# A change to a kernel

A Trainium2 kernel in Tile for eight cores. Each change is traced through the code before it is run; then its result is given, and at the end why.

## The reference

~~~python
import numpy as np
import jax
import jax.numpy as jnp
def _softmax(x, axis=-1):
    return jax.nn.softmax(x, axis=axis)
def _gelu(x):
    return jax.nn.gelu(x, approximate=True)
def _silu(x):
    return jax.nn.silu(x)
def _sigmoid(x):
    return jax.nn.sigmoid(x)
def _layernorm(x, axis=-1, eps=1e-05):
    m = jnp.mean(x, axis=axis, keepdims=True)
    v = jnp.var(x, axis=axis, keepdims=True)
    return (x - m) / jnp.sqrt(v + eps)
def _scatter_add(tgt, idx, src, axis=0):
    return tgt.at[idx].add(src)
def _segment_sum(src, seg, n):
    return jax.ops.segment_sum(src, seg, n)
kernel_name = 'mk_adj_resnorm_d1_adj_r2_c4870f'
def setup_float32(seed: int=0):
    np.random.seed(seed)
    _w = jnp.asarray
    def _rec_inputs():
        import jax
        import jax.numpy as jnp
        _gk = jax.random.key(0)
        x = -0.001547 + 1.001 * jax.random.normal(jax.random.fold_in(_gk, 1), (1354, 64), jnp.float32)
        _w = (1.0 + jnp.arange(1354, dtype=jnp.float32)) ** (-0.5)
        _w = _w / _w.mean()
        _pij = jnp.clip(0.0118168 * _w[:, None] * _w[None, :], 0.0, 1.0)
        _a = jax.random.uniform(jax.random.fold_in(_gk, 2), (1354, 1354)) < _pij
        _a = jnp.logical_or(_a, jnp.eye(1354, dtype=bool))
        _af = _a.astype(jnp.float32)
        _af = _af * jax.random.uniform(jax.random.fold_in(_gk, 3), (1354, 1354), jnp.float32, 0.05, 1)
        adj = _af
        return (x, adj)
    x, adj = _rec_inputs()
    def _L0_gnn_setup():
        import jax, jax.numpy as jnp
        import numpy as np
        def _laplacian(A):
            d = jnp.sum(A, axis=-1)
            dinv = 1.0 / jnp.sqrt(d)
            return A * dinv[:, None] * dinv[None, :]
        def _poly(A, theta):
            t = jax.nn.sigmoid(theta)
            N = A.shape[-1]
            P = jnp.eye(N, dtype=A.dtype)
            seg = P
            for i in range(theta.shape[0]):
                seg = seg @ A
                P = P + seg * t[i]
            return P
        key = jax.random.key(0)
        k1, k2, k3, k4 = jax.random.split(key, 4)
        N, DIN, DOUT, K_CHEB = (2048, 64, 64, 2)
        return {'x': jax.random.normal(k1, (N, DIN), dtype=jnp.float32), 'A': jax.random.uniform(k2, (N, N), dtype=jnp.float32), 'theta': jax.random.normal(k3, (K_CHEB,), dtype=jnp.float32), 'W': jax.random.normal(k4, (DOUT, DIN), dtype=jnp.float32) / np.float32(np.sqrt(DIN)), 'b': jnp.zeros((DOUT,), dtype=jnp.float32), 'k': 4}
    _L0_gnn_all = _L0_gnn_setup()
    _L0_gnn_in = {k: v for k, v in _L0_gnn_all.items() if k in ('theta', 'W', 'b')}
    del _L0_gnn_all
    return {'x': x, 'adj': adj, 'L0_gnn_theta': _L0_gnn_in['theta'], 'L0_gnn_W': _L0_gnn_in['W'], 'L0_gnn_b': _L0_gnn_in['b']}
def reference_float32(x, adj, L0_gnn_theta, L0_gnn_W, L0_gnn_b):
    import jax
    import jax.numpy as jnp
    def _L0_gnn_ref(x, A, theta, W, b, k):
        import jax, jax.numpy as jnp
        import numpy as np
        def _laplacian(A):
            d = jnp.sum(A, axis=-1)
            dinv = 1.0 / jnp.sqrt(d)
            return A * dinv[:, None] * dinv[None, :]
        def _poly(A, theta):
            t = jax.nn.sigmoid(theta)
            N = A.shape[-1]
            P = jnp.eye(N, dtype=A.dtype)
            seg = P
            for i in range(theta.shape[0]):
                seg = seg @ A
                P = P + seg * t[i]
            return P
        S = _laplacian(A)
        S = _poly(S, theta)
        S = _laplacian(S)
        rank = jnp.argsort(jnp.argsort(-S, axis=-1), axis=-1)
        mask = jnp.where(rank < k, jnp.float32(1.0), jnp.float32(0.0))
        S = S * mask
        x = S @ x
        return x @ W.T + b
    x = _layernorm(x + _L0_gnn_ref(x, adj, L0_gnn_theta, L0_gnn_W, L0_gnn_b, 4), axis=-1)
    return x
_drawn_inputs = setup_float32
def setup_float32(seed=0):
    import zlib
    import numpy as np
    out = dict(_drawn_inputs(seed))
    spreads = {'L0_gnn_b': (0.0, 0.1)}
    factors = {'L0_gnn_theta': 64.0}
    for name, (base, spread) in spreads.items():
        noise = np.random.default_rng([zlib.crc32(name.encode()), seed]).standard_normal(out[name].shape)
        drawn = base * np.exp(spread * noise) if base else spread * noise
        out[name] = jnp.asarray(drawn.astype(out[name].dtype))
    for name, factor in factors.items():
        out[name] = (out[name] * factor).astype(out[name].dtype)
    return out
def setup_inputs():
    return {k: jnp.asarray(v).astype(jnp.bfloat16) for k, v in setup_float32(0).items()}
def reference(**inputs):
    out = reference_float32(**{k: v.astype(jnp.float32) for k, v in inputs.items()})
    return jax.tree.map(lambda v: v.astype(jnp.bfloat16), out)
~~~

## The kernel

This version passes the check below.

~~~python
import numpy as np
import concourse.bass as bass
from concourse import mybir
BF = mybir.dt.bfloat16
F32 = mybir.dt.float32
ALU = mybir.AluOpType
ACTF = mybir.ActivationFunctionType
ET = mybir.EngineType
N = 1354
R = 176
NT = 11
NB = 11
HB = (80, 96)
HO = (0, 80)
def region(b, h):
    c, o = (b // 2, b % 2) if b < 6 else ((3, 0), (4, 0), (3, 1), (5, 0), (4, 1))[b - 6]
    return c, o * R + HO[h]
def col(t):
    return 2 * t if t < 5 else 2 * (t - 5) + 1
CH = [(0, 256), (256, 512), (512, 768), (768, 1024), (1024, 1280), (1280, N)]
def input_shard_spec():
    return {}
def kernel(tc, ins, outs):
    nc = tc.nc
    x, A, theta, W, bias, out = (
        ins["x"], ins["adj"], ins["L0_gnn_theta"], ins["L0_gnn_W"], ins["L0_gnn_b"], outs[0],
    )
    G8 = [list(range(8))]
    sync = mybir.DependencyInfo(mybir.DependencyClass.Sync, mybir.DependencyReason.DATA)
    tab = np.zeros((8, 128, 16), np.float32)
    for r in range(8):
        for m in range(16):
            tab[r, 16 * r + m, m] = 1.0
    tabd = nc.inline_tensor(tab.reshape(1024, 16), name="rank_rows")
    pid = nc.sync.partition_id()
    apid = nc.scalar.partition_id()
    with tc.sbuf_pool(name="sb", bufs=1) as sb, tc.psum_pool(name="ps", bufs=2) as pp, tc.psum_pool(name="pT", bufs=1) as pT:
        def ps(shape, dt=F32):
            return pp.tile(shape, dt, tag="ps", name="ps")
        def st(shape, dt, name):
            return sb.tile(shape, dt, name=name)
        Aa = st([128, NT, N], BF, "Aa")
        own = st([96, 2, 8 * R], BF, "own")
        ATf = st([128, NT * R + 32], BF, "ATf")
        Lf = st([128, NT * R + 32], BF, "Lf")
        AT = ATf[:, 0:NT * R].rearrange("p (t r) -> p t r", r=R)
        L = Lf[:, 0:NT * R].rearrange("p (t r) -> p t r", r=R)
        E = st([128, 16], F32, "E")
        Ed = st([128, 12, 16], F32, "Ed")
        junk = st([96, 2, N], BF, "junk")
        ident = st([128, 128], BF, "ident")
        idf = st([128, 128], F32, "idf")
        zz = st([128, 2 * R], BF, "zz")
        xj = st([128, 10, 64], BF, "xj")
        xl = st([74, 64], BF, "xl")
        xT = st([64, NB, 128], BF, "xT")
        cen = st([64, 64], BF, "cen")
        xW = st([128, NB, 64], BF, "xW")
        Wt = st([64, 64], BF, "Wt")
        WT = st([64, 64], BF, "WT")
        xo = st([96, 2, 64], BF, "xo")
        bb = st([96, 64], BF, "bb")
        xb = st([96, 2, 64], F32, "xb")
        xbm = st([96, 2], F32, "xbm")
        th = st([128, 2], BF, "th")
        tt = st([128, 2], F32, "tt")
        eps = st([96, 1], F32, "eps")
        warm = st([96, 1], F32, "warm")
        sg = [st([128, 2 * R], BF, f"sg{i}") for i in range(3)]
        Gh = [st([128, 2 * R + 32], BF, f"Gh{i}") for i in range(3)]
        xWh = st([128, 6, 64], BF, "xWh")
        xbc = st([96, 2, 64], F32, "xbc")
        sco = st([96, 2], F32, "sco")
        epb = st([96, 2], F32, "epb")
        W6 = (2 * R, 2 * R, 2 * R, 2 * R, 2 * R, R)
        Gt = [st([128, W6[i]], F32, f"G{i}") for i in range(6)]
        St = [st([128, W6[i] + 32], BF, f"S{i}") for i in range(6)]
        dk = st([128, 12], F32, "dk")
        sel = st([36, 12], BF, "sel")
        lk = st([128, 12], F32, "lk")
        rd = st([128, 12], F32, "rd")
        u0 = st([128, 12, 1], BF, "u0")
        yk = st([128, 12], F32, "yk")
        u1 = st([128, 12, 2], BF, "u1")
        yo = st([96, 2], F32, "yo")
        wo = st([96, 2], F32, "wo")
        res = st([96, 2, 64], BF, "res")
        every = st([88, 16, 64], BF, "every")
        dp = st([96, 2, 2], F32, "dp")
        dsum = st([96, 2], F32, "dsum")
        sdo = st([96, 2], F32, "sdo")
        sto = st([96, 2], F32, "sto")
        yt = st([96, 2], F32, "yt")
        co = st([96, 2], F32, "co")
        cj = st([128, 12], F32, "cj")
        e = st([128, 12], F32, "e")
        ic3 = st([128, 3, 12], BF, "ic3")
        icS = st([36, 128], BF, "icS")
        icT = st([36, 12, 128], BF, "icT")
        t8 = st([96, 2, 8], F32, "t8")
        top = st([96, 2, 13, 8], F32, "top")
        TT = st([128, 2, 3, 8, 32], F32, "TT")
        cand = st([128, 2, 3, 3, 8], F32, "cand")
        with tc.collective(replica_groups=G8, shared_outs=[dk[:], yk[:], cj[:], every[:]], sems=5) as cc, \
                tc.manual_schedule(engines={ET.PE, ET.Activation, ET.DVE, ET.SP, ET.Pool}):
            s_d, s_y, s_w, s_o, s_p = cc.sems
            nc.vector.memset(eps[:], 1e-5)
            nc.scalar.dma_start(out=th[:], in_=theta[:].partition_broadcast(128))
            nc.scalar.activation(warm[:], eps[:], ACTF.Sigmoid)
            def own_rows(dst, src, eng, pid, eng1, r1):
                v = src[0:1280, :].rearrange("(b m) j -> b m j", m=128)
                ra = nc.s_assert_within(pid * 16 + 1280 - ((pid + 3) >> 3) * 48, 0, 1344,
                                        skip_runtime_bounds_check_because="16 * rank + 1280, 48 less from rank 5 on")
                rb = nc.s_assert_within((pid & 3) * 16 + 1290, 0, 1348,
                                        skip_runtime_bounds_check_because="16 * (rank mod 4) + 1290")
                eng.dma_start(out=dst[0:80, 0], in_=v[0:5, bass.ds(pid * 16, 16), :])
                eng1.dma_start(out=dst[0:80, 1], in_=v[5:10, bass.ds(r1 * 16, 16), :])
                eng.dma_start(out=dst[80:90, 1], in_=src[bass.ds(ra, 10), :])
                eng.dma_start(out=dst[90:96, 1], in_=src[bass.ds(rb, 6), :])
            def load_rows(i, t0=0, t1=10, after=None):
                c0, c1 = CH[i]
                d = nc.sync.dma_start(out=Aa[:, t0:t1, c0:c1],
                                      in_=A[128 * t0:128 * t1, c0:c1].rearrange("(t p) j -> p t j", p=128))
                if after is not None:
                    tc.add_manual_dep(d.ins, after.ins.name, sync,
                                      reason="exchanges go ahead of the rows in the DMA queue")
            def load_last(i):
                c0, c1 = CH[i]
                nc.sync.dma_start(out=Aa[0:74, 10, c0:c1], in_=A[1280:N, c0:c1])
            own_rows(own[:, :, 0:N], A, nc.sync, pid, nc.scalar, apid)
            nc.sync.dma_start(out=xj[:], in_=x[0:1280, :].rearrange("(p b) f -> p b f", b=10))
            load_rows(0, 0, 7)
            nc.sync.dma_start(out=E[:], in_=tabd[bass.ds(pid * 128, 128), :])
            nc.gpsimd.memset(ident[:], 0.0)
            nc.gpsimd.affine_select(out=ident[:], in_=ident[:], compare_op=ALU.not_equal, fill=1.0, base=0,
                                    pattern=[[-1, 128]], channel_multiplier=1)
            nc.gpsimd.dma_start(out=xl[:], in_=x[1280:N, :])
            nc.gpsimd.dma_start(out=Wt[:], in_=W[:, :])
            nc.gpsimd.memset(cen[:], -1.0 / 64)
            nc.gpsimd.affine_select(out=cen[:], in_=cen[:], compare_op=ALU.not_equal, fill=1.0 - 1.0 / 64, base=0,
                                    pattern=[[-1, 64]], channel_multiplier=1)
            nc.gpsimd.memset(sel[:], 0.0)
            for z in range(3):
                nc.gpsimd.affine_select(out=sel[:], in_=sel[:], compare_op=ALU.not_equal, fill=1.0, base=-12 * z,
                                        pattern=[[-1, 12]], channel_multiplier=1)
            nc.vector.memset(zz[:], 0.0)
            nc.vector.memset(own[:, :, N:8 * R], 0.0)
            nc.vector.memset(Gt[4][:], 0.0)
            nc.vector.memset(Gt[5][:], 0.0)
            for i in range(6):
                nc.vector.memset(St[i][:, W6[i]:], 0.0)
            for i in range(3):
                nc.vector.memset(Gh[i][:, 2 * R:], 0.0)
            nc.vector.memset(xo[:], 0.0)
            nc.vector.memset(dp[:], 0.5)
            nc.vector.memset(ATf[:, NT * R:], 0.0)
            nc.vector.memset(Lf[:, NT * R:], 0.0)
            nc.vector.memset(top[:], 0.0)
            nc.vector.memset(t8[:], 0.0)
            nc.vector.tensor_copy(idf[:], ident[:])
            nc.scalar.activation(tt[:], th[:], ACTF.Sigmoid)
            nc.scalar.activation(warm[:], eps[:], ACTF.Abs_reciprocal_sqrt)
            Tf = [pT.tile([128, 512], F32, tag=f"T{i}", name="T") for i in range(6)]
            Tb = [v[:, 0:2 * R] for v in Tf]
            def pair(v):
                return v.rearrange("p (o r) -> p o r", r=R)
            def t_zero(c):
                nc.tensor.matmul(Tb[c][:], zz[:, 0:128], zz[:], start=True, stop=False, skip_group_check=True)
            for c in (0, 1, 2, 3, 4, 5, 0, 1, 2, 3, 4):
                t_zero(c)
            nc.gpsimd.dma_start(out=bb[:], in_=bias[:].partition_broadcast(96))
            gpid = nc.gpsimd.partition_id()
            def own_sum(h, k):
                m = HB[h]
                i = nc.vector.tensor_scalar(junk[0:m, h, 0:k], own[0:m, h, 0:k], 1.0, 0.0, ALU.mult, ALU.add,
                                            accum_out=dp[0:m, h, 0:1])
                nc.scalar.activation(junk[0:m, h, k:N], own[0:m, h, k:N], ACTF.Copy, accum_out=dp[0:m, h, 1:2])
                return i
            def own_t(h, pa, ts):
                m = HB[h]
                return [nc.tensor.transpose(pa[:, k, 0:m], own[0:m, h, 128 * t:128 * t + 128], ident[0:m, 0:m])
                        for k, t in enumerate(ts)]
            v0, v2, v3 = (Tb[c][:].bitcast(BF) for c in (0, 2, 3))
            pa0 = v3[:, 0:640].rearrange("p (t m) -> p t m", m=80)
            pa3 = v0[:, 0:240].rearrange("p (t m) -> p t m", m=80)
            pa2 = v0[:, 240:336].unsqueeze(1)
            px1 = v2[0:64, 0:256].rearrange("p (b n) -> p b n", n=128)
            pxl = v2[0:64, 256:330]
            own_sum(0, 900)
            own_t(0, pa0, range(8))
            own_t(0, pa3, range(8, 11))
            di = own_sum(1, 900)
            nc.vector.tensor_tensor(dsum[:], dp[:, :, 0], dp[:, :, 1], ALU.add)
            own_pat = "R (b s) f -> S (R s) (b f)"
            inc = cc.remote_dma_broadcast_einops(dk[:], dsum[:], remote_sem=s_d, repeat=own_pat, sizes={"s": 16, "b": 6})
            cc.wait_inc(s_d, inc, acquire=[dk[:]])
            pa1 = ps([128, 10, 96], BF)
            oi = own_t(1, pa1, range(10))
            own_t(1, pa2, [10])
            nc.vector.tensor_copy(AT[:, 8:, 0:80], pa3)
            nc.vector.tensor_copy(AT[:, 10, 80:R], pa2[:, 0, :])
            nc.vector.tensor_copy(AT[:, 0:8, 0:80], pa0)
            nc.scalar.copy(AT[:, 5:10, 80:R], pa1[:, 5:10])
            nc.vector.tensor_copy(AT[:, 0:5, 80:R], pa1[:, 0:5])
            load_rows(0, 7, 10, oi[4])
            load_last(0)
            load_rows(1, 0, 5)
            xTv = xT[:, 0:10, :].rearrange("d b p -> d (b p)").rearrange("d (p b) -> d b p", b=10)
            px0 = ps([64, 8, 128], BF)
            for b in range(8, 10):
                nc.tensor.transpose(px1[:, b - 8, :], xj[:, b, :], ident[:])
            nc.tensor.transpose(pxl, xl[:], ident[0:74, 0:74])
            nc.scalar.copy(xTv[:, 8:10], px1)
            nc.scalar.copy(xT[:, 10, 0:74], pxl)
            for b in range(8):
                nc.tensor.transpose(px0[:, b, :], xj[:, b, :], ident[:])
            t_zero(3)
            t_zero(2)
            def t_init(c):
                o, i = ((pair(Tb[c][:]), AT[:, 2 * c:2 * c + 2, :]) if c < 3 else
                        (pair(Tb[c][:]), AT[:, 6:9:2, :] if c == 3 else AT[:, 7:11:3, :]) if c < 5 else
                        (Tb[5][:, 0:R], AT[:, 9, :]))
                nc.scalar.activation(o, i, ACTF.Copy, scale=tt[:, 0:1])
            def t_diag(*bs):
                c, o = region(bs[0], 0)
                o += 16 * bs[0]
                k = col(bs[0])
                if len(bs) == 1:
                    v, d = Tb[c][:, o:o + 16], Ed[:, k, :]
                else:
                    v = Tf[c][:, o:o + 384].rearrange("p (o w) -> p o w", w=192)[:, :, 0:16]
                    d = Ed[:, k:col(bs[1]) + 1:col(bs[1]) - k, :]
                nc.vector.tensor_tensor(v, v, d, ALU.add)
            nc.scalar.activation(u0[:, :, 0], dk[:], ACTF.Abs_reciprocal_sqrt)
            nc.scalar.activation(sdo[:], dsum[:], ACTF.Abs_reciprocal_sqrt)
            nc.vector.reciprocal(rd[:], dk[:])
            nc.scalar.activation(lk[:], rd[:], ACTF.Copy, scale=tt[:, 1:2])
            def scale_rows(eng, t):
                k = slice(col(t), col(t) + 1)
                if eng is nc.scalar:
                    nc.scalar.activation(L[:, t, :], AT[:, t, :], ACTF.Copy, scale=lk[:, k])
                elif eng is nc.gpsimd:
                    eng.tensor_scalar(L[:, t, :], AT[:, t, :], lk[:, k], None, ALU.mult)
                elif t < 2:
                    return eng.tensor_scalar(L[:, t, :], AT[:, t, :], rd[:, k], tt[:, 1:2], ALU.mult, ALU.mult)
                else:
                    return eng.tensor_scalar(L[:, t, :], AT[:, t, :], lk[:, k], None, ALU.mult)
            li = [scale_rows(nc.vector, t) for t in (0, 1, 2, 3, 4, 6, 10)]
            scale_rows(nc.gpsimd, 9)
            scale_rows(nc.scalar, 5)
            def matvec(pv, m, v):
                for h in range(2):
                    for t in range(NT):
                        o = t * R + HO[h]
                        nc.tensor.matmul(pv[:, h], m[:, o:o + 128], v[:, col(t)],
                                         start=False, stop=(t == NT - 1), skip_group_check=True)
            py = Tb[5][:, R:R + 2].unsqueeze(2)
            matvec(py, ATf, u0)
            nc.scalar.copy(yo[:].unsqueeze(2), py[0:96])
            scale_rows(nc.scalar, 8)
            scale_rows(nc.scalar, 7)
            inc = cc.remote_dma_broadcast_einops(yk[:], yo[:], remote_sem=s_y, repeat=own_pat, sizes={"s": 16, "b": 6})
            cc.wait_inc(s_y, inc, acquire=[yk[:]])
            nc.gpsimd.tensor_tensor(Ed[:], E[:].unsqueeze(1).to_broadcast([128, 12, 16]),
                                    dk[:].unsqueeze(2).to_broadcast([128, 12, 16]), ALU.mult)
            own_rows(xo, x, nc.gpsimd, gpid, nc.gpsimd, gpid)
            nc.vector.tensor_copy(u1[:, :, 0], yk[:])
            nc.vector.tensor_tensor(u1[:, :, 1], yk[:], u1[:, :, 0], ALU.subtract)
            nc.vector.tensor_tensor(sdo[:], sdo[:], dsum[:], ALU.mult)
            nc.vector.tensor_scalar(sto[:], sdo[:], tt[0:96, 0:1], None, ALU.mult)
            for h in range(2):
                nc.vector.scalar_tensor_tensor(yt[:, h:h + 1], yo[:, h:h + 1], sto[:, h:h + 1], dsum[:, h:h + 1], ALU.mult, ALU.add)
            load_rows(1, 5, 10, li[0])
            load_last(1)
            load_rows(2, 0, 5)
            load_rows(2, 5, 10)
            for i in (2, 3, 4, 5):
                load_last(i)
            def block(b, ts=range(NT), h=None):
                n = 128 if b < 10 else 74
                c, o = region(b, h or 0)
                i0, i1 = (0, R) if h is None else (HO[h], HO[h] + HB[h])
                for t in ts:
                    k = 128 if t < 10 else 74
                    nc.tensor.matmul(Tb[c][0:n, o:o + i1 - i0], Aa[0:k, t, 128 * b:128 * b + n], L[0:k, t, i0:i1],
                                     start=(b == 0 and t == 0), stop=(t == NT - 1), skip_group_check=True)
            block(0, (0,))
            pw = ps([64, 64])
            nc.tensor.matmul(pw[:], Wt[:], cen[:], start=True, stop=True, skip_group_check=True)
            nc.scalar.copy(WT[:], pw[:])
            block(0, (1, 5, 2, 3, 9, 4, 8, 6, 10, 7))
            t_init(1)
            nc.scalar.copy(xTv[:, 0:8], px0[:])
            t_init(2)
            block(1, range(4))
            pz = Tb[5][:, R + 8:R + 12].rearrange("p (h z) -> p h z", z=2)
            matvec(pz, Lf, u1)
            block(1, range(4, NT))
            t_diag(2, 3)
            nc.vector.tensor_reduce(wo[:], pz[0:96], mybir.AxisListType.X, ALU.add)
            for h in range(2):
                nc.vector.scalar_tensor_tensor(wo[:, h:h + 1], wo[:, h:h + 1], sdo[:, h:h + 1], yt[:, h:h + 1],
                                               ALU.mult, ALU.add)
            ci = nc.scalar.activation(co[:], wo[:], ACTF.Abs_reciprocal_sqrt)
            inc = cc.remote_dma_broadcast_einops(cj[:], co[:], remote_sem=s_w, repeat=own_pat, sizes={"s": 16, "b": 6})
            cc.wait_inc(s_w, inc, acquire=[cj[:]])
            load_rows(3, 0, 5, ci)
            load_rows(3, 5, 10)
            load_rows(4, 0, 5)
            load_rows(4, 5, 10)
            load_rows(5)
            t_init(3)
            t_init(4)
            t_diag(4)
            t_diag(5)
            nc.vector.scalar_tensor_tensor(pair(Tb[0][:]), AT[:, 0:2, :], tt[:, 0:1], pair(Tb[0][:]), ALU.mult, ALU.add)
            t_diag(0, 1)
            block(2)
            block(3)
            nc.vector.reciprocal(e[:], cj[:])
            nc.vector.tensor_scalar(e[:], e[:], -0.5, None, ALU.mult)
            nc.vector.tensor_copy(ic3[:, 0], e[:])
            nc.vector.tensor_copy(ic3[:, 2], e[:])
            nc.vector.tensor_tensor(ic3[:, 1], e[:], ic3[:, 0], ALU.subtract)
            t_init(5)
            for b in (6, 7, 8, 10, 9):
                t_diag(b)
            def xw(g):
                bs = range(0, 6) if g == 0 else range(6, NB)
                px = ps([128, 6, 64], F32)
                for b in bs:
                    n = 128 if b < 10 else 74
                    nc.tensor.matmul(px[0:n, b - bs[0], :], xT[:, b, 0:n], WT[:], start=True, stop=True,
                                     skip_group_check=True)
                if g == 0:
                    nc.scalar.activation(xWh[:], px[:], ACTF.Copy, scale=0.5)
                else:
                    nc.scalar.copy(xW[:, 6:10, :], px[:, 0:4])
                    nc.scalar.copy(xW[0:74, 10, :], px[0:74, 4])
            def icvec():
                pi = ps([36, 128], BF)
                nc.tensor.transpose(pi[:], ic3[:].rearrange("p z c -> p (z c)"), ident[:])
                nc.scalar.copy(icS[:], pi[:])
            def evac(b, h=None):
                c, o = region(b, h or 0)
                n = 128 if b < 10 else 74
                w = R if h is None else HB[h]
                nc.scalar.activation(Gt[c][0:n, o:o + w], Tb[c][0:n, o:o + w], ACTF.Copy, scale=cj[0:n, col(b):col(b) + 1])
            F, Z = 1, 0
            def to_rows(dst, b, h):
                c, o = region(b, h)
                n = 128 if b < 10 else 74
                nc.tensor.transpose(dst, Gt[c][0:n, o:o + HB[h]], idf[0:n, 0:n])
            def squares(c):
                for h in range(2):
                    nc.vector.transpose(TT[:, h, :, 2 * c:2 * c + 2, :].rearrange("p c k b -> p k c b"),
                                        pair(Gt[c][:])[:, :, HO[h]:HO[h] + 96].rearrange("p k (c b) -> p k c b", b=32))
            def square(b):
                for h in (F, Z):
                    c, o = region(b, h)
                    nc.vector.transpose(TT[:, h, :, b, :], Gt[c][:, o:o + 96].rearrange("p (c b) -> p c b", b=32))
            def square_max(p):
                k0, k1 = ((0, 4), (4, 6), (6, 8))[p]
                for k in range(3):
                    for h in (F, Z):
                        nc.vector.max(cand[:, h, k, p, :], TT[:, h, k, k0:k1, :].rearrange("p k b -> p (k b)"))
            def gather_max():
                for k in range(3):
                    for q in range(4):
                        cp = nc.gpsimd.tensor_copy if k == 0 or q == 0 else nc.scalar.copy if k == 2 and q < 3 else nc.vector.tensor_copy
                        cp(top[32 * k:32 * k + 32, :, 3 * q:3 * q + 3, :], cand[32 * q:32 * q + 32, :, k])
            def centre_own(part):
                p = nc.gpsimd
                if part:
                    p.tensor_scalar(xbm[:], xbm[:], 1.0 / 64, None, ALU.mult)
                    p.tensor_tensor(xb[:], xb[:], xbm[:].unsqueeze(2).to_broadcast([96, 2, 64]), ALU.subtract)
                    p.tensor_tensor(xbc[:], xb[:], sco[:].unsqueeze(2).to_broadcast([96, 2, 64]), ALU.mult)
                    return
                p.tensor_tensor(xb[:], xo[:], bb[:].unsqueeze(1).to_broadcast([96, 2, 64]), ALU.add)
                nc.vector.tensor_reduce(xbm[:], xb[:], mybir.AxisListType.X, ALU.add)
                p.tensor_tensor(sco[:], wo[:], co[:], ALU.mult)
                p.tensor_scalar(epb[:], wo[:], 1e-5, None, ALU.mult)
            def keep_warm(k):
                for c in range(k):
                    nc.tensor.matmul(Tb[c % 4][:], zz[:, 0:128], zz[:], start=False, stop=False, skip_group_check=True)
            def icmask(k0, k1):
                nc.gpsimd.tensor_tensor(icT[:, k0:k1], icS[:].unsqueeze(1).to_broadcast([36, k1 - k0, 128]),
                                        sel[:, k0:k1].unsqueeze(2).to_broadcast([36, k1 - k0, 128]), ALU.mult)
            for b in range(4):
                evac(b)
            block(4)
            xw(0)
            squares(0)
            squares(1)
            square_max(0)
            centre_own(0)
            nc.scalar.copy(Gh[0][:, 0:2 * R], Gt[0][:])
            nc.scalar.copy(Gh[1][:, 0:2 * R], Gt[1][:])
            block(5)
            evac(4)
            evac(5)
            icvec()
            xw(1)
            icmask(0, 6)
            centre_own(1)
            squares(2)
            square_max(1)
            block(6)
            evac(6)
            square(6)
            block(7)
            evac(7)
            square(7)
            square_max(2)
            pr = [None, None]
            pr[F] = Tb[5][:, R + 64:R + 128]
            def aggregate(b, src, xs, h, last):
                n = 128 if b < 10 else 74
                c, o = region(b, h)
                m = 128 if h == 0 or src is Gh else HB[h]
                nc.tensor.matmul(pr[h][0:m, :], src[c][0:n, o:o + m], xs[0:n, b, :],
                                 start=False, stop=last, skip_group_check=True)
            def early(h):
                m = HB[h]
                nc.tensor.matmul(pr[h], idf[0:m, :], xbc[0:m, h, :], start=(h == Z), stop=False, skip_group_check=True)
                for b in range(6):
                    aggregate(b, Gh, xWh, h, False)
            def pm_rows(h):
                n = 128
                c, o = region(8, h)
                v = Tf[h][0:HB[h], 2 * R:2 * R + 128]
                nc.tensor.matmul(v, Gt[c][0:n, o:o + HB[h]], idf[:], start=False, stop=True, is_transpose=True,
                                 skip_group_check=True)
                return v
            def top_last(h):
                nc.vector.max(top[0:HB[h], h, 12, :], pm[h])
            def top_rows(h):
                nc.vector.max(pn[h][0:HB[h], 202:210], top[0:HB[h], h].rearrange("p c e -> p (c e)"))
            def top_final(h):
                nc.vector.max(t8[0:HB[h], h, :], pn[h][0:HB[h], :])
            pm, pn = [None, None], [None, None]
            block(8, h=F)
            evac(8, F)
            block(9, h=F)
            evac(9, F)
            block(10, h=F)
            evac(10, F)
            pm[F] = pm_rows(F)
            top_last(F)
            gather_max()
            icmask(6, 12)
            pn[F] = ps([96, 210])
            to_rows(pn[F][0:HB[F], 0:128], 9, F)
            block(8, h=Z)
            evac(8, Z)
            nc.scalar.copy(Gh[2][:, 0:2 * R], Gt[2][:])
            to_rows(pn[F][0:HB[F], 128:202], 10, F)
            top_rows(F)
            top_final(F)
            block(9, h=Z)
            evac(9, Z)
            pm[Z] = pm_rows(Z)
            block(10, h=Z)
            evac(10, Z)
            pn[Z] = ps([96, 210])
            to_rows(pn[Z][0:HB[Z], 0:128], 9, Z)
            th3 = st([96, 2, 36], BF, "th3")
            thv = st([96, 2], F32, "thv")
            thT = st([36, R], BF, "thT")
            pt = [None, None]
            sq = st([96, 2, 64], F32, "sq")
            vs = st([96, 2], F32, "vs")
            rs = st([96, 2], F32, "rs")
            def threshold(h, between=None):
                m = HB[h]
                nc.vector.tensor_tensor(th3[0:m, h, 0:24], t8[0:m, h, 3:4].to_broadcast([m, 24]),
                                        t8[0:m, h, 4:5].to_broadcast([m, 24]), ALU.add)
                nc.vector.tensor_tensor(thv[0:m, h:h + 1], t8[0:m, h, 3:4], t8[0:m, h, 4:5], ALU.add)
                if between is not None:
                    between()
                nc.vector.tensor_tensor(th3[0:m, h, 24:36], thv[0:m, h:h + 1].to_broadcast([m, 12]), th3[0:m, h, 0:12],
                                        ALU.subtract)
            def threshold_row(h):
                pt[h] = ps([36, 96], BF)
                nc.tensor.transpose(pt[h][:, 0:HB[h]], th3[0:HB[h], h, :], ident[0:HB[h], 0:HB[h]])
            def threshold_copy(h):
                nc.scalar.copy(thT[:, HO[h]:HO[h] + HB[h]], pt[h][:, 0:HB[h]])
            def compare(h, bs):
                for b in bs:
                    c, o = region(b, h)
                    n = 128 if b < 10 else 74
                    nc.tensor.matmul(Tb[c][0:n, o:o + HB[h]], icT[:, col(b), 0:n], thT[:, HO[h]:HO[h] + HB[h]],
                                     start=False, stop=True, skip_group_check=True)
            def half(v, c, h):
                if c < 5:
                    return pair(v[c][:, 0:2 * R])[:, :, HO[h]:HO[h] + HB[h]]
                return v[c][:, HO[h]:HO[h] + HB[h]]
            def direct(c, h):
                nc.vector.scalar_tensor_tensor(half(St, c, h), half(Tb, c, h), 0.0, half(Gt, c, h), ALU.is_ge, ALU.mult)
            def sign(c, h):
                nc.scalar.activation(half(sg, c, h), half(Tb, c, h), ACTF.Sign)
            def signed(eng, c, h):
                eng.tensor_tensor(half(St, c, h), half(sg, c, h), half(Gh, c, h), ALU.mult)
            def late(h, bs, last=True):
                for b in bs:
                    aggregate(b, St, xWh if b < 6 else xW, h, last and b == bs[-1])
            def normalise(h):
                m = HB[h]
                nc.scalar.activation(sq[0:m, h, :], pr[h][0:m], ACTF.Square, accum_out=vs[0:m, h:h + 1])
                nc.scalar.activation(rs[0:m, h:h + 1], vs[0:m, h:h + 1], ACTF.Abs_reciprocal_sqrt, bias=epb[0:m, h:h + 1],
                                     scale=1.0 / 64)
                if h == F:
                    nc.vector.tensor_scalar(res[0:m, h, :], pr[h][0:m], rs[0:m, h:h + 1], None, ALU.mult)
                else:
                    nc.scalar.activation(res[0:m, h, :], pr[h][0:m], ACTF.Copy, scale=rs[0:m, h:h + 1])
            threshold(F)
            top_last(Z)
            top_rows(Z)
            threshold_row(F)
            threshold_copy(F)
            early(F)
            to_rows(pn[Z][0:HB[Z], 128:202], 10, Z)
            top_final(Z)
            threshold(Z)
            compare(F, (0, 1, 2, 3, 4, 5, 6, 8, 9, 7, 10))
            sign(0, F)
            signed(nc.gpsimd, 0, F)
            sign(1, F)
            direct(3, F)
            sign(2, F)
            direct(5, F)
            direct(4, F)
            signed(nc.vector, 1, F)
            signed(nc.vector, 2, F)
            threshold_row(Z)
            threshold_copy(Z)
            pr[Z] = ps([128, 64])
            early(Z)
            compare(Z, (7, 10, 0, 1, 6, 8, 2, 3, 9, 4, 5))
            sign(0, Z)
            signed(nc.gpsimd, 0, Z)
            direct(4, Z)
            sign(1, Z)
            direct(3, Z)
            sign(2, Z)
            direct(5, Z)
            signed(nc.vector, 1, Z)
            signed(nc.vector, 2, Z)
            late(F, (6, 8, 9, 7, 10, 2, 3, 0, 1, 4, 5))
            normalise(F)
            late(Z, (7, 10, 6, 8, 9, 2, 3, 0, 1, 4, 5))
            normalise(Z)
            incs = [None, None]
            for h in (F, Z):
                m = HB[h]
                incs[h] = cc.remote_dma_broadcast_einops(every[40 * h:40 * h + m // 2], res[0:m, h, :], remote_sem=(s_o, s_p)[h],
                                                         repeat="R (b s) f -> S (b R) s f", sizes={"s": 16, "b": m // 16})
            ov = out[0:1344, :].rearrange("(p r) f -> p (r f)", r=16)
            ev = every[:].rearrange("p s f -> p (s f)")
            cc.wait_inc(s_p, incs[1], acquire=[every[40:88]])
            nc.sync.dma_start(out=ov[40:84], in_=ev[40:84])
            nc.gpsimd.dma_start(out=out[1344:N, :].rearrange("r f -> (r f)").unsqueeze(0), in_=ev[84:85, 0:640])
            cc.wait_inc(s_o, incs[0], acquire=[every[0:40]])
            nc.sync.dma_start(out=ov[0:40], in_=ev[0:40])
~~~

## The check

Each version is built for the chip and then run in the instruction-level simulator with its race detector on. The run must end, and the outputs must be finite and agree with the reference within bounds. A version can fail by a data race, a semaphore race, a deadlock, NaN or inf, wrong values, a read of memory that it has not written, or a refusal by the build. The simulator fills memory that was never written with NaN and refuses most reads of bytes that still belong to an earlier tile. Tile gives a tile its slot at its first write; tiles of one tag take their slots in the order in which the code first writes them, while other ready work may be reordered; a deadlock over slots is found when the kernel is built. The race detector takes semaphore waits and drains, with what follows from them, as order. Queue order serves between TensorE's matmuls and transposes, except in the row-tile case below; on another engine it does not order a compute instruction's write after an earlier compute instruction's read, whatever the distance. It also counts as data races, when nothing orders them, two engines on one PSUM bank and 32-partition quadrant, reads included; two matmuls from different row tiles of one tiling mode into one bank and quadrant; and two Pool instructions in which different Q7 cores both read or both write the same 16 partitions, the cores being counted from each operand's start partition. A wait on an engine's compute instruction covers its earlier compute instructions. Most reads of SBUF or PSUM bytes last written under another tensor's name are refused, padding included.

## Change 1, to the kernel above

~~~diff
--- before.py
+++ after.py
@@ -124,9 +124,12 @@
                 if after is not None:
                     tc.add_manual_dep(d.ins, after.ins.name, sync,
                                       reason="exchanges go ahead of the rows in the DMA queue")
-            def load_last(i):
+            def load_last(i, after=None):
                 c0, c1 = CH[i]
-                nc.sync.dma_start(out=Aa[0:74, 10, c0:c1], in_=A[1280:N, c0:c1])
+                d = nc.sync.dma_start(out=Aa[0:74, 10, c0:c1], in_=A[1280:N, c0:c1])
+                if after is not None:
+                    tc.add_manual_dep(d.ins, after.ins.name, sync,
+                                      reason="exchanges go ahead of the rows in the DMA queue")
             own_rows(own[:, :, 0:N], A, nc.sync, pid, nc.scalar, apid)
             nc.sync.dma_start(out=xj[:], in_=x[0:1280, :].rearrange("(p b) f -> p b f", b=10))
             load_rows(0, 0, 7)
@@ -263,7 +266,6 @@
             cc.wait_inc(s_y, inc, acquire=[yk[:]])
             nc.gpsimd.tensor_tensor(Ed[:], E[:].unsqueeze(1).to_broadcast([128, 12, 16]),
                                     dk[:].unsqueeze(2).to_broadcast([128, 12, 16]), ALU.mult)
-            own_rows(xo, x, nc.gpsimd, gpid, nc.gpsimd, gpid)
             nc.vector.tensor_copy(u1[:, :, 0], yk[:])
             nc.vector.tensor_tensor(u1[:, :, 1], yk[:], u1[:, :, 0], ALU.subtract)
             nc.vector.tensor_tensor(sdo[:], sdo[:], dsum[:], ALU.mult)
@@ -274,8 +276,7 @@
             load_last(1)
             load_rows(2, 0, 5)
             load_rows(2, 5, 10)
-            for i in (2, 3, 4, 5):
-                load_last(i)
+            load_last(2)
             def block(b, ts=range(NT), h=None):
                 n = 128 if b < 10 else 74
                 c, o = region(b, h or 0)
@@ -299,16 +300,20 @@
             t_diag(2, 3)
             nc.vector.tensor_reduce(wo[:], pz[0:96], mybir.AxisListType.X, ALU.add)
             for h in range(2):
-                nc.vector.scalar_tensor_tensor(wo[:, h:h + 1], wo[:, h:h + 1], sdo[:, h:h + 1], yt[:, h:h + 1],
+                wi = nc.vector.scalar_tensor_tensor(wo[:, h:h + 1], wo[:, h:h + 1], sdo[:, h:h + 1], yt[:, h:h + 1],
                                                ALU.mult, ALU.add)
             ci = nc.scalar.activation(co[:], wo[:], ACTF.Abs_reciprocal_sqrt)
             inc = cc.remote_dma_broadcast_einops(cj[:], co[:], remote_sem=s_w, repeat=own_pat, sizes={"s": 16, "b": 6})
+            own_rows(xo, x, nc.gpsimd, gpid, nc.gpsimd, gpid)
             cc.wait_inc(s_w, inc, acquire=[cj[:]])
-            load_rows(3, 0, 5, ci)
+            load_rows(3, 0, 5, wi)
             load_rows(3, 5, 10)
+            load_last(3)
             load_rows(4, 0, 5)
             load_rows(4, 5, 10)
+            load_last(4)
             load_rows(5)
+            load_last(5)
             t_init(3)
             t_init(4)
             t_diag(4)
@@ -355,20 +360,21 @@
                 for h in range(2):
                     nc.vector.transpose(TT[:, h, :, 2 * c:2 * c + 2, :].rearrange("p c k b -> p k c b"),
                                         pair(Gt[c][:])[:, :, HO[h]:HO[h] + 96].rearrange("p k (c b) -> p k c b", b=32))
-            def square(b):
-                for h in (F, Z):
+            def square(b, hs=(1, 0)):
+                for h in hs:
                     c, o = region(b, h)
                     nc.vector.transpose(TT[:, h, :, b, :], Gt[c][:, o:o + 96].rearrange("p (c b) -> p c b", b=32))
-            def square_max(p):
+            def square_max(p, hs=(1, 0)):
                 k0, k1 = ((0, 4), (4, 6), (6, 8))[p]
                 for k in range(3):
-                    for h in (F, Z):
+                    for h in hs:
                         nc.vector.max(cand[:, h, k, p, :], TT[:, h, k, k0:k1, :].rearrange("p k b -> p (k b)"))
-            def gather_max():
-                for k in range(3):
+            def gather_max(h):
+                P, V, C = nc.gpsimd.tensor_copy, nc.vector.tensor_copy, nc.scalar.copy
+                for k, cps in enumerate(((P, P, P, P), (C, C, C, V), (V, V, V, V)) if h == F else
+                                        ((P, P, P, P), (V, V, V, V), (V, V, V, V))):
                     for q in range(4):
-                        cp = nc.gpsimd.tensor_copy if k == 0 or q == 0 else nc.scalar.copy if k == 2 and q < 3 else nc.vector.tensor_copy
-                        cp(top[32 * k:32 * k + 32, :, 3 * q:3 * q + 3, :], cand[32 * q:32 * q + 32, :, k])
+                        cps[q](top[32 * k:32 * k + 32, h, 3 * q:3 * q + 3, :], cand[32 * q:32 * q + 32, h, k])
             def centre_own(part):
                 p = nc.gpsimd
                 if part:
@@ -377,7 +383,6 @@
                     p.tensor_tensor(xbc[:], xb[:], sco[:].unsqueeze(2).to_broadcast([96, 2, 64]), ALU.mult)
                     return
                 p.tensor_tensor(xb[:], xo[:], bb[:].unsqueeze(1).to_broadcast([96, 2, 64]), ALU.add)
-                nc.vector.tensor_reduce(xbm[:], xb[:], mybir.AxisListType.X, ALU.add)
                 p.tensor_tensor(sco[:], wo[:], co[:], ALU.mult)
                 p.tensor_scalar(epb[:], wo[:], 1e-5, None, ALU.mult)
             def keep_warm(k):
@@ -393,7 +398,6 @@
             squares(0)
             squares(1)
             square_max(0)
-            centre_own(0)
             nc.scalar.copy(Gh[0][:, 0:2 * R], Gt[0][:])
             nc.scalar.copy(Gh[1][:, 0:2 * R], Gt[1][:])
             block(5)
@@ -401,8 +405,8 @@
             evac(5)
             icvec()
             xw(1)
-            icmask(0, 6)
-            centre_own(1)
+            icmask(0, 9)
+            centre_own(0)
             squares(2)
             square_max(1)
             block(6)
@@ -410,21 +414,20 @@
             square(6)
             block(7)
             evac(7)
-            square(7)
-            square_max(2)
+            square(7, (F,))
+            square_max(2, (F,))
             pr = [None, None]
-            pr[F] = Tb[5][:, R + 64:R + 128]
-            def aggregate(b, src, xs, h, last):
+            def aggregate(b, src, xs, h, last, first=False):
                 n = 128 if b < 10 else 74
                 c, o = region(b, h)
                 m = 128 if h == 0 or src is Gh else HB[h]
                 nc.tensor.matmul(pr[h][0:m, :], src[c][0:n, o:o + m], xs[0:n, b, :],
-                                 start=False, stop=last, skip_group_check=True)
+                                 start=first, stop=last, skip_group_check=True)
             def early(h):
                 m = HB[h]
-                nc.tensor.matmul(pr[h], idf[0:m, :], xbc[0:m, h, :], start=(h == Z), stop=False, skip_group_check=True)
                 for b in range(6):
-                    aggregate(b, Gh, xWh, h, False)
+                    aggregate(b, Gh, xWh, h, False, b == 0)
+                nc.tensor.matmul(pr[h], idf[0:m, :], xbc[0:m, h, :], start=False, stop=False, skip_group_check=True)
             def pm_rows(h):
                 n = 128
                 c, o = region(8, h)
@@ -443,27 +446,20 @@
             evac(8, F)
             block(9, h=F)
             evac(9, F)
+            gather_max(F)
             block(10, h=F)
             evac(10, F)
             pm[F] = pm_rows(F)
             top_last(F)
-            gather_max()
-            icmask(6, 12)
             pn[F] = ps([96, 210])
             to_rows(pn[F][0:HB[F], 0:128], 9, F)
-            block(8, h=Z)
+            top_rows(F)
+            block(8, range(0, 3), h=Z)
+            to_rows(pn[F][0:HB[F], 128:202], 10, F)
+            square(7, (Z,))
+            top_final(F)
+            block(8, range(3, NT), h=Z)
             evac(8, Z)
-            nc.scalar.copy(Gh[2][:, 0:2 * R], Gt[2][:])
-            to_rows(pn[F][0:HB[F], 128:202], 10, F)
-            top_rows(F)
-            top_final(F)
-            block(9, h=Z)
-            evac(9, Z)
-            pm[Z] = pm_rows(Z)
-            block(10, h=Z)
-            evac(10, Z)
-            pn[Z] = ps([96, 210])
-            to_rows(pn[Z][0:HB[Z], 0:128], 9, Z)
             th3 = st([96, 2, 36], BF, "th3")
             thv = st([96, 2], F32, "thv")
             thT = st([36, R], BF, "thT")
@@ -481,8 +477,9 @@
                 nc.vector.tensor_tensor(th3[0:m, h, 24:36], thv[0:m, h:h + 1].to_broadcast([m, 12]), th3[0:m, h, 0:12],
                                         ALU.subtract)
             def threshold_row(h):
-                pt[h] = ps([36, 96], BF)
-                nc.tensor.transpose(pt[h][:, 0:HB[h]], th3[0:HB[h], h, :], ident[0:HB[h], 0:HB[h]])
+                pt[h] = Tf[2 if h == F else 3][0:36, 2 * R:2 * R + HB[h]]
+                nc.tensor.matmul(pt[h], th3[0:HB[h], h, :], ident[0:HB[h], 0:HB[h]], start=False, stop=True,
+                                 skip_group_check=True)
             def threshold_copy(h):
                 nc.scalar.copy(thT[:, HO[h]:HO[h] + HB[h]], pt[h][:, 0:HB[h]])
             def compare(h, bs):
@@ -514,26 +511,40 @@
                 else:
                     nc.scalar.activation(res[0:m, h, :], pr[h][0:m], ACTF.Copy, scale=rs[0:m, h:h + 1])
             threshold(F)
+            square_max(2, (Z,))
+            gather_max(Z)
+            icmask(9, 12)
+            nc.vector.tensor_reduce(xbm[:], xb[:], mybir.AxisListType.X, ALU.add)
+            centre_own(1)
+            block(9, h=Z)
+            evac(9, Z)
+            nc.scalar.copy(Gh[2][:, 0:2 * R], Gt[2][:])
+            pm[Z] = pm_rows(Z)
             top_last(Z)
+            pn[Z] = ps([96, 210])
+            block(10, h=Z)
+            evac(10, Z)
+            to_rows(pn[Z][0:HB[Z], 0:128], 9, Z)
             top_rows(Z)
             threshold_row(F)
             threshold_copy(F)
-            early(F)
+            compare(F, (6, 8, 0, 1, 2, 3))
             to_rows(pn[Z][0:HB[Z], 128:202], 10, Z)
+            compare(F, (9, 4, 5, 7, 10))
+            direct(3, F)
             top_final(Z)
-            threshold(Z)
-            compare(F, (0, 1, 2, 3, 4, 5, 6, 8, 9, 7, 10))
             sign(0, F)
             signed(nc.gpsimd, 0, F)
             sign(1, F)
-            direct(3, F)
             sign(2, F)
-            direct(5, F)
+            pr[F] = ps([128, 64])
+            early(F)
+            threshold(Z, lambda: direct(5, F))
+            threshold_row(Z)
+            threshold_copy(Z)
             direct(4, F)
             signed(nc.vector, 1, F)
             signed(nc.vector, 2, F)
-            threshold_row(Z)
-            threshold_copy(Z)
             pr[Z] = ps([128, 64])
             early(Z)
             compare(Z, (7, 10, 0, 1, 6, 8, 2, 3, 9, 4, 5))
@@ -546,7 +557,7 @@
             direct(5, Z)
             signed(nc.vector, 1, Z)
             signed(nc.vector, 2, Z)
-            late(F, (6, 8, 9, 7, 10, 2, 3, 0, 1, 4, 5))
+            late(F, (6, 8, 9, 7, 10, 0, 1, 2, 3, 4, 5))
             normalise(F)
             late(Z, (7, 10, 6, 8, 9, 2, 3, 0, 1, 4, 5))
             normalise(Z)
~~~

### Trace

1. Hunks in order.
 - `load_last` gains an unused `after`. `own_rows(xo, ...)` moves behind the `s_w` broadcast. `load_last(3..5)` move next to their `load_rows`, and `load_rows(3, 0, 5, wi)` hangs on a DVE instruction.
 - `square`, `square_max` and `gather_max` are split by half (TT, cand, top).
 - The `xbm` reduce leaves `centre_own`; `centre_own` moves later. `icmask` splits 0:9 / 9:12.
 - `pr[F]` leaves bank T5 for tag `ps`; `early` starts its group with `aggregate(b == 0)`.
 - `block(8, h=Z)` is cut at t=3, and the Z work for blocks 9 and 10 moves behind `threshold(F)`.
 - `threshold_row` becomes a matmul into `Tf[2]` / `Tf[3]`, columns 352 up.
 - Compare, direct and late orders are rearranged.

2. Are all rows of `Aa` loaded before use? `load_last(0)` and `(1)` stay, covering blocks 0 to 3 (columns 0:512). `load_last(2)` covers 512:768 for blocks 4, 5; `(3)` 768:1024 for 6, 7; `(4)` 1024:1280 for 8, 9; `(5)` 1280:1354 for 10. Each call stands before the first `block` that reads it, so the tile dependency exists. `wi` is the h=1 `scalar_tensor_tensor`, earlier in program order, so the manual edge points backward. It only changes when the load begins.

3. Does moving `own_rows(xo)` leave a reader ahead? The only reader is `p.tensor_tensor(xb[:], xo[:], ...)` in `centre_own(0)`, now after `icmask(0, 9)`. The memset of `xo` precedes the DMAs. Rows 80:96 of half 0 keep the zeros. `s_w` is untouched: one broadcast, one `wait_inc` with its own `inc`.

4. `xbm`: Pool writes `xb` in `centre_own(0)`, DVE reduces it after `icmask(9, 12)`, then `centre_own(1)` scales `xbm` and makes `xbc`. `early(F)` reads `xbc` later. `sco` and `epb` are made from `wo` and `co` in part 0. Every read follows its write.

5. Candidates for F: `squares(0..2)` fill TT k 0..5 for both halves, `square(6)` both, `square(7, (F,))` F. `square_max(2, (F,))` reads k 6:8 of h=1, all written. `gather_max(F)` then reads cand p 0..2 of h=1. For Z: `square(7, (Z,))` reads `Gt[4][:, 0:96]`, written by `evac(7)`; `square_max(2, (Z,))` and `gather_max(Z)` follow. Shapes: `top[32k.., h, 3q:3q+3, :]` is [32, 3, 8] and `cand[32q.., h, k]` is [32, 3, 8]. Twelve copies fill slots 0..11, and `top_last` slot 12. `top_rows(F)` now runs before the second transpose into `pn[F]`, but reads only `top`.

6. Pool cores in `gather_max`: k=0, q=0..3 start their output at partition 0 and their input at 32q, 32 partitions each, so cores 0 and 1 do all of them. Do different cores touch the same bytes of `top`? Both halves write partitions 0:32 with core 0 on 0:16 and core 1 on 16:32. Each `cand` quadrant is likewise read by the same two cores. No other Pool instruction touches either tensor. Closed as far as these two tensors go.

7. `icmask(0, 9)` and `(9, 12)` together cover `icT` columns 0..11; the highest used is `col(10)` = 11. Both calls precede the first `compare`.

8. `ps` slots, two banks. First writes in order: pa1, px0, pw, px of `xw(0)`, pi, px of `xw(1)`, `pn[F]`, `pn[Z]`, `pr[F]`, `pr[Z]`. `pn[F]` is last read by `top_final(F)`, far before `early(F)`. `pn[Z]` is last read by `top_final(Z)`, before `threshold(Z)` and `early(Z)`. Could a slot wait point forward? None of the readers depends on `pr`, so no cycle. Two tiles live at the end fit two slots.

9. Accumulation in `pr`. First trip: `aggregate(0, Gh, ...)` has m = 128, since `src is Gh`, and `start=True`. It clears the bank's bits over four quadrants and writes 128×64. Then b=1..5 add, the `xbc` matmul adds over 128 rows, and `late` adds on 0:96 (F) or 128 (Z). For h=F, b=1 the columns are 256:384, exactly the width of `Gh`, whose tail 352:384 is zeroed. `Gh[2]` is copied before `early(F)`. The two groups sit in different banks, so neither start clears the other.

10. `threshold_row(F)`: `th3[0:96, h, :]` is [96, 36] stationary, `ident[0:96, 0:96]` moving, output [36, 96] at `Tf[2][0:36, 352:448]`, within 512 columns. `start=False`: does it add to NaN? The Trainium skill's PSUM page says a first matmul clears the bits of the whole 2 KiB bank on its quadrants, and a later one overwrites where the bit is clear. The last starts in banks 2 and 3 are `t_zero(2)` and `t_zero(3)`, with M=128, setting only columns 0:352. Later starting matmuls go to bank 0 (`b == 0 and t == 0`) or to `ps`. `pm_rows` uses `Tf[1]` and `Tf[0]`. So columns 352 up of banks 2 and 3 are clear, and the result is an exact copy of the bf16 values. Z gives [36, 80] at `Tf[3][.., 352:432]`.

11. Bank sharing: `threshold_copy(F)` on ScalarE reads bank 2 while PE goes on. `compare` needs `thT`, hence waits for it. For Z, `threshold_row(Z)` writes bank 3 after `direct(3, F)` read it; both access tile `Tf[3]`, and Tile serialises same-bank pairs of two engines. The K=96, 80 and 36 operands all start at partition 0, so no second row position arises.

12. `direct(3, F)` needs compares 6 and 8: in the first group. `direct(5, F)` needs 9, `direct(4, F)` needs 7 and 10, `sign(2, F)` needs 4 and 5: all issued earlier. `direct(5, F)` inside `threshold(Z)` touches only T5, `Gt[5]` and `St[5]`. `late(Z)` reads 48 columns of the F half of `St`, written by then.

13. `block(8)` cut at t=3: `start` is false for b=8, so 0..2 and 3..10 accumulate across transposes that go to the `ps` bank. `pm_rows(Z)` follows `evac(8, Z)`; `to_rows(.., 10, Z)` follows `evac(10, Z)`.

14. No hunk leads to a fault. The riskiest new access is the non-starting matmul into columns 352 up of banks 2 and 3. It is closed by `t_zero(3)` and `t_zero(2)`, whose `start=True` leaves those bits clear. What remains is the unprinted ordering inside the collective helper. The forecast is a pass.

Verdict before the run: it passes the check (chance of passing: 80 in 100).

### Result

The version passed the check.

## Why change 1 passed

A near version gave wrong values:

~~~text
AssertionError: relative error 1.202958e-01 > 2e-2
assert 0.12029582156679387 < 0.02
~~~

From that version to this one:

~~~diff
--- before.py
+++ after.py
@@ -197,5 +197,4 @@
             own_pat = "R (b s) f -> S (R s) (b f)"
             inc = cc.remote_dma_broadcast_einops(dk[:], dsum[:], remote_sem=s_d, repeat=own_pat, sizes={"s": 16, "b": 6})
-            own_rows(xo, x, nc.gpsimd, gpid, nc.gpsimd, gpid)
             cc.wait_inc(s_d, inc, acquire=[dk[:]])
             pa1 = ps([128, 10, 96], BF)
@@ -278,4 +277,5 @@
             load_rows(2, 0, 5)
             load_rows(2, 5, 10)
+            load_last(2)
             def block(b, ts=range(NT), h=None):
                 n = 128 if b < 10 else 74
@@ -301,11 +301,11 @@
             nc.vector.tensor_reduce(wo[:], pz[0:96], mybir.AxisListType.X, ALU.add)
             for h in range(2):
-                nc.vector.scalar_tensor_tensor(wo[:, h:h + 1], wo[:, h:h + 1], sdo[:, h:h + 1], yt[:, h:h + 1],
+                wi = nc.vector.scalar_tensor_tensor(wo[:, h:h + 1], wo[:, h:h + 1], sdo[:, h:h + 1], yt[:, h:h + 1],
                                                ALU.mult, ALU.add)
             ci = nc.scalar.activation(co[:], wo[:], ACTF.Abs_reciprocal_sqrt)
             inc = cc.remote_dma_broadcast_einops(cj[:], co[:], remote_sem=s_w, repeat=own_pat, sizes={"s": 16, "b": 6})
+            own_rows(xo, x, nc.gpsimd, gpid, nc.gpsimd, gpid)
             cc.wait_inc(s_w, inc, acquire=[cj[:]])
-            load_last(2, ci)
-            load_rows(3, 0, 5)
+            load_rows(3, 0, 5, wi)
             load_rows(3, 5, 10)
             load_last(3)
@@ -399,5 +399,4 @@
             squares(1)
             square_max(0)
-            centre_own(0)
             nc.scalar.copy(Gh[0][:, 0:2 * R], Gt[0][:])
             nc.scalar.copy(Gh[1][:, 0:2 * R], Gt[1][:])
@@ -408,4 +407,5 @@
             xw(1)
             icmask(0, 9)
+            centre_own(0)
             squares(2)
             square_max(1)
@@ -478,7 +478,7 @@
                                         ALU.subtract)
             def threshold_row(h):
-                pt[h] = Tf[2][0:36, 2 * R:2 * R + 48].bitcast(BF)
-                nc.tensor.matmul(pt[h][:, 0:HB[h]], th3[0:HB[h], h, :], ident[0:HB[h], 0:HB[h]], start=False, stop=True,
-                                 is_transpose=True, skip_group_check=True)
+                pt[h] = Tf[2 if h == F else 3][0:36, 2 * R:2 * R + HB[h]]
+                nc.tensor.matmul(pt[h], th3[0:HB[h], h, :], ident[0:HB[h], 0:HB[h]], start=False, stop=True,
+                                 skip_group_check=True)
             def threshold_copy(h):
                 nc.scalar.copy(thT[:, HO[h]:HO[h] + HB[h]], pt[h][:, 0:HB[h]])
~~~

The place most easily broken is the threshold row, written into banks whose columns 0:352 still hold the scores to which `compare` must add.

The rule is the Trainium skill's PSUM page: a PE transpose of 1- or 2-byte elements clears the bank's written bits whatever its `first_mm` flag, while a plain matmul without `first_mm` clears none and overwrites where a bit is clear.

The near version wrote `pt[h]` as a bf16 bitcast of `Tf[2]` with `is_transpose=True`. Its 36 output partitions touch two quadrants, so the bits of partitions 0:64 of bank 2 go. `compare` (`start=False`) for blocks 4 and 5 then stores the negative threshold term there instead of adding it to the score. `sign(2, F)` and `sign(2, Z)` likely reject those entries, which fits finite values with relative error 0.12. The message names no tensor; of the differing lines only these alter arithmetic.

The passing version drops `is_transpose`, so bits 0:352 survive. Columns from 352 up have clear bits after `t_zero(2)` and `t_zero(3)`, so the row is stored exactly. `2 if h == F else 3` also matters: a second such matmul in bank 2 would add to the first row.

`pm_rows` keeps `is_transpose=True` with `start=False`, but on fp32, which the page's clearing rule does not name.

On a chip. No chip run of this version is shown, and a pass in the simulator leaves that open.

The trace in hindsight. Step 10 decided it. It showed that the non-starting matmul meets clear bits in columns 352 up, and step 14 rightly ranked that access as the riskiest. Both asked only whether old data would be added there; neither said that the bits of columns 0:352 must survive for the later `compare`, which is what the near version lost.

The pass settles, for the simulator, the doubt in step 14 about "the unprinted ordering inside the collective helper".

To carry over. When a small result is parked in spare columns of a PSUM bank that holds an open accumulation, check both that its own columns have clear bits or hold zeros and that the instruction leaves the other columns' bits set; a 2-byte PE transpose clears them in every quadrant it writes, even with `start=False`.
